# Router logits for the first three token groups moved from TensorE transposes and matmuls to VectorE multiply-reduce steps with streamed broadcast gate columns

A Trainium2 kernel in raw Bass, reviewed for correctness before it was run.

## The reference

~~~python
import numpy as np
import jax
import jax.numpy as jnp
def _softmax(x, axis=-1):
    return jax.nn.softmax(x, axis=axis)
def _gelu(x):
    return jax.nn.gelu(x, approximate=True)
def _silu(x):
    return jax.nn.silu(x)
def _sigmoid(x):
    return jax.nn.sigmoid(x)
def _layernorm(x, axis=-1, eps=1e-05):
    m = jnp.mean(x, axis=axis, keepdims=True)
    v = jnp.var(x, axis=axis, keepdims=True)
    return (x - m) / jnp.sqrt(v + eps)
def _scatter_add(tgt, idx, src, axis=0):
    return tgt.at[idx].add(src)
def _segment_sum(src, seg, n):
    return jax.ops.segment_sum(src, seg, n)
kernel_name = 'mk_adaln_ffn_d1_seqx_r4_1ecc4f'
def setup_inputs(seed: int=0):
    np.random.seed(seed)
    _w = jnp.asarray
    def _rec_inputs():
        import jax
        import jax.numpy as jnp
        _rk = jax.random.key(seed)
        x = 7.22e-05 + 1 * jax.random.normal(jax.random.fold_in(_rk, 1), (8, 256, 1024), jnp.float32)
        _lenS = 256 - jax.random.randint(jax.random.fold_in(_rk, 7), (8,), 0, max(1, 256 // 4) + 1, jnp.int32)
        _lenS2 = 256 - jax.random.randint(jax.random.fold_in(_rk, 8), (8,), 0, max(1, 256 // 4) + 1, jnp.int32)
        itok_B_2_6 = jax.random.randint(jax.random.fold_in(_rk, 11), (8,), 2, 7, jnp.int32)
        return (x, itok_B_2_6)
    x, itok_B_2_6 = _rec_inputs()
    def _L0_cond_setup():
        import jax, jax.numpy as jnp
        import numpy as np
        B, N, H, F = (4, 128, 1024, 2752)
        L, R, RANK = (1, 16, 16)
        SCALE = 0.5
        key = jax.random.key(seed)
        ks = jax.random.split(key, 12)
        nrm = lambda k, shape, fan: jax.random.normal(k, shape, jnp.float32) * fan ** (-0.5)
        inp = {'x': jax.random.normal(ks[0], (B, N, H), jnp.float32), 'W_gate': nrm(ks[1], (F, H), H), 'W_up': nrm(ks[2], (F, H), H), 'W_down': nrm(ks[3], (H, F), F), 'A_gate': nrm(ks[4], (L, R, RANK, H), H), 'B_gate': nrm(ks[5], (L, R, F, RANK), RANK), 'A_up': nrm(ks[6], (L, R, RANK, H), H), 'B_up': nrm(ks[7], (L, R, F, RANK), RANK), 'A_down': nrm(ks[8], (L, R, RANK, F), F), 'B_down': nrm(ks[9], (L, R, H, RANK), RANK), 'lora_indices': jax.random.randint(ks[10], (B,), 0, R), 'layer_idx': 0}
        return inp
    _L0_cond_all = _L0_cond_setup()
    _L0_cond_in = {k: v for k, v in _L0_cond_all.items() if k in ('W_gate', 'W_up', 'W_down', 'A_gate', 'B_gate', 'A_up', 'B_up', 'A_down', 'B_down')}
    del _L0_cond_all
    def _L0_ffn_setup():
        import jax, jax.numpy as jnp
        import numpy as np
        TOP_K = 2
        key = jax.random.key(seed)
        k0, k1, k2 = jax.random.split(key, 3)
        B, S, D, H, E = (4, 512, 1024, 1024, 8)
        sc = 1.0 / np.sqrt(D).astype(np.float32)
        x = jax.random.normal(k0, (B, S, D), dtype=jnp.float32)
        W_gate = jax.random.normal(k1, (D, E), dtype=jnp.float32) * sc
        b_gate = jnp.zeros((E,), dtype=jnp.float32)
        W_e = jax.random.normal(k2, (E, D, H), dtype=jnp.float32) * sc
        b_e = jnp.zeros((E, H), dtype=jnp.float32)
        return {'x': x, 'W_gate': W_gate, 'b_gate': b_gate, 'W_e': W_e, 'b_e': b_e}
    _L0_ffn_all = _L0_ffn_setup()
    _L0_ffn_in = {k: v for k, v in _L0_ffn_all.items() if k in ('W_gate', 'b_gate', 'W_e', 'b_e')}
    del _L0_ffn_all
    return {'x': x, 'itok_B_2_6': itok_B_2_6, 'L0_cond_W_gate': _L0_cond_in['W_gate'], 'L0_cond_W_up': _L0_cond_in['W_up'], 'L0_cond_W_down': _L0_cond_in['W_down'], 'L0_cond_A_gate': _L0_cond_in['A_gate'], 'L0_cond_B_gate': _L0_cond_in['B_gate'], 'L0_cond_A_up': _L0_cond_in['A_up'], 'L0_cond_B_up': _L0_cond_in['B_up'], 'L0_cond_A_down': _L0_cond_in['A_down'], 'L0_cond_B_down': _L0_cond_in['B_down'], 'L0_ffn_W_gate': _L0_ffn_in['W_gate'], 'L0_ffn_b_gate': _L0_ffn_in['b_gate'], 'L0_ffn_W_e': _L0_ffn_in['W_e'], 'L0_ffn_b_e': _L0_ffn_in['b_e']}
def reference(x, itok_B_2_6, L0_cond_W_gate, L0_cond_W_up, L0_cond_W_down, L0_cond_A_gate, L0_cond_B_gate, L0_cond_A_up, L0_cond_B_up, L0_cond_A_down, L0_cond_B_down, L0_ffn_W_gate, L0_ffn_b_gate, L0_ffn_W_e, L0_ffn_b_e):
    import jax
    import jax.numpy as jnp
    def _L0_cond_ref(x, W_gate, W_up, W_down, A_gate, B_gate, A_up, B_up, A_down, B_down, lora_indices, layer_idx):
        import jax, jax.numpy as jnp
        import numpy as np
        B, N, H, F = (4, 128, 1024, 2752)
        L, R, RANK = (1, 16, 16)
        SCALE = 0.5
        def lora_add(base, inp, A, B):
            Ab = A[layer_idx][lora_indices]
            Bb = B[layer_idx][lora_indices]
            t = jnp.einsum('bri,bni->bnr', Ab, inp)
            return base + jnp.einsum('bor,bnr->bno', Bb, t) * SCALE
        gate = lora_add(jnp.einsum('bnh,fh->bnf', x, W_gate), x, A_gate, B_gate)
        up = lora_add(jnp.einsum('bnh,fh->bnf', x, W_up), x, A_up, B_up)
        act = jax.nn.silu(gate) * up
        down = lora_add(jnp.einsum('bnf,hf->bnh', act, W_down), act, A_down, B_down)
        return down
    def _L0_ffn_ref(x, W_gate, b_gate, W_e, b_e):
        import jax, jax.numpy as jnp
        import numpy as np
        TOP_K = 2
        logits = x @ W_gate + b_gate
        _, top_idx = jax.lax.top_k(logits, TOP_K)
        y_all = jax.nn.relu(jnp.einsum('bsd,edh->bseh', x, W_e) + b_e)
        y = jnp.take_along_axis(y_all, top_idx[..., None], axis=2)
        return y.mean(axis=2)
    x = x + _L0_ffn_ref(_L0_cond_ref(x, L0_cond_W_gate, L0_cond_W_up, L0_cond_W_down, L0_cond_A_gate, L0_cond_B_gate, L0_cond_A_up, L0_cond_B_up, L0_cond_A_down, L0_cond_B_down, itok_B_2_6, 0), L0_ffn_W_gate, L0_ffn_b_gate, L0_ffn_W_e, L0_ffn_b_e)
    return x
_drawn_inputs = setup_inputs
def setup_inputs(seed=0):
    import zlib
    import numpy as np
    out = dict(_drawn_inputs(seed))
    spreads = {'L0_ffn_b_gate': (0.0, 0.1), 'L0_ffn_b_e': (0.0, 0.1)}
    factors = {}
    for name, (base, spread) in spreads.items():
        noise = np.random.default_rng([zlib.crc32(name.encode()), seed]).standard_normal(out[name].shape)
        drawn = base * np.exp(spread * noise) if base else spread * noise
        out[name] = jnp.asarray(drawn.astype(out[name].dtype))
    for name, factor in factors.items():
        out[name] = (out[name] * factor).astype(out[name].dtype)
    return out
~~~

## The kernel before

This version passed the check below.

Parts that the change does not touch are left out, as marked.

~~~python
from contextlib import ExitStack
import concourse.bass as bass
from concourse import mybir
F32 = mybir.dt.float32
F32R = mybir.dt.float32r
BF16 = mybir.dt.bfloat16
I32 = mybir.dt.int32
U32 = mybir.dt.uint32
ALU = mybir.AluOpType
ACT = mybir.ActivationFunctionType
AX = mybir.AxisListType
T = 2048
H = 1024
F = 2752
NG = 4
NC = 22
NU = 65
S2 = 43
NE = 8
NB = 39
NBP = 40
RW = 3
XAT = [S2 + 4, S2 + 7, S2 + 10, S2 + 13]
EARLY = {(0, 0): S2 + 3, (0, 1): S2 + 5, (0, 2): S2 + 7, (0, 3): S2 + 9, (0, 4): S2 + 15, (0, 5): S2 + 16,
         (0, 6): S2 + 17, (0, 7): S2 + 18, (1, 0): S2 + 19, (1, 1): S2 + 20, (1, 2): S2 + 21}
class Jobs:
    def __init__(self):
        self.jobs = []
    def add(self, key, fn, *args):
        self.jobs.append((key, len(self.jobs), fn, args))
    def run(self, eng):
        for _, _, fn, args in sorted(self.jobs, key=lambda j: j[:2]):
            fn(eng, *args)
def unit_gate(g, c):
    return g * NU + 2 * c
def unit_up(g, c):
    return g * NU + (2 * c + 1 if c < NC - 1 else 2 * c)
def unit_down(g, h, j):
    return g * NU + S2 + 11 * h + j
def piece_list():
    out = [("w", 0, 0)] + [("x", 0, i) for i in range(4)]
    for g in range(NG):
        for n in range(NU):
            if g + 1 < NG and n in XAT:
                out.append(("x", g + 1, XAT.index(n)))
            if g == NG - 1:
                out += [("e", e, k) for e, k in EARLY if EARLY[e, k] == n]
            if (g, n) != (0, 0):
                out.append(("w", g, n))
    for e in range(NE):
        for k in range(8):
            if (e, k) not in EARLY:
                out.append(("e", e, k))
    return out
def build(nc, xp, xn, wp, agu, bgu, bdn, itok, wgt, bg, we, be, cst_f, cst_i, ident_d, ut_d, out):
    pieces = piece_list()
    at = {p: i for i, p in enumerate(pieces)}
    LT = [(q, h, h) for q in range(12) for h in range(2)]
    LT += [(12 + t, 0, t % 2) for t in range(4)] + [(12 + t, 1, t % 2) for t in range(4)]
    LT_AT = {(q, h): m for m, (q, h, _) in enumerate(LT)}
    NP = len(pieces)
    ctx = ExitStack()
    with ctx:
        def sb(name, shape, dt):
            return ctx.enter_context(nc.sbuf_tensor(name, shape, dt))
        def sem(name):
            return ctx.enter_context(nc.semaphore(name))
        XO, AO = 0, 8192
        BO = AO + 21 * 1024 + 512
        LO = BO + 2 * 512
        LA = 38 * 32 + 96
        RN = LO + 2 * LA
        R = sb("R", [128, RN], F32R)
        ring = sb("ring", [128, RW * 2048], F32R)
        TT = sb("TT", [96, 3, 512], F32R)
        raw = sb("raw", [128, RW, 1024], F32)
        braw = sb("braw", [96, 2, 512], F32)
        araw = sb("araw", [128, 2, 608], F32)
        ybuf = sb("ybuf", [128, 4, 1024], F32)
        sbuf2 = sb("sbuf2", [128, 4, 512], F32)
        ytp = sb("ytp", [128, 1024], F32)
        ident = sb("ident", [128, 128], F32)
        ut = sb("ut", [128, 256], BF16)
        cf = sb("cf", [128, 352], F32)
        ci = sb("ci", [128, 32], F32)
        wg_s = sb("wg_s", [128, 8, 8], F32)
        bg_s = sb("bg_s", [128, 8], F32)
        Lg = sb("Lg", [128, 16, 8], F32)
        mx = sb("mx", [128, 16, 8], F32)
        mi = sb("mi", [128, 16, 8], U32)
        lorai = sb("lorai", [128, 8], I32)
        loraf = sb("loraf", [128, 8], F32)
        idx_a = sb("idx_a", [128, 8], U32)
        idx_b = sb("idx_b", [128, 8, NC], U32)
        idx_d = sb("idx_d", [128, 8, 2], U32)
        gidx = sb("gidx", [128, NBP], U32)
        sidx = sb("sidx", [128, NBP], U32)
# ... lines 98 to 102 left out
        PS = ctx.enter_context(nc.psum_tensor("PS", [128, 8, 512], F32))
        def x_t(part, k):
            return R[:, XO + part * 4096 + k * 512: XO + part * 4096 + (k + 1) * 512]
        def act_t(c, part):
            o = AO + c * 1024 + part * 512
            return R[:, o:o + 512]
        def b_t(slot):
            return R[0:96, BO + slot * 512: BO + (slot + 1) * 512]
        def a_t(b):
            return R[:, LO + b * LA: LO + (b + 1) * LA]
# ... lines 113 to 115 left out
        def s_w_t(e, k, part):
            o = (e % 2) * 16384 + k * 2048 + part * 1024
            return R[:, o:o + 1024]
        s_c = sem("s_c")
        s_cb = sem("s_cb")
        s_init = sem("s_init")
        s_idx = sem("s_idx")
        s_raw = [sem(f"s_raw{i}") for i in range(RW)]
        s_hi, s_lo = sem("s_hi"), sem("s_lo")
        s_pe = sem("s_pe")
        s_silu, s_a, s_ah = sem("s_silu"), sem("s_a"), sem("s_ah")
        s_act, s_u21 = sem("s_act"), sem("s_u21")
        s_braw = [sem("s_braw0"), sem("s_braw1")]
        s_bh, s_bl = sem("s_bh"), sem("s_bl")
        s_ar, s_lh, s_ll = sem("s_ar"), sem("s_lh"), sem("s_ll")
        s_t, s_th, s_tl = sem("s_t"), sem("s_th"), sem("s_tl")
        s_z = sem("s_z")
        s_ya, s_yd = sem("s_ya"), sem("s_yd")
        s_yst = sem("s_yst")
        s_lt, s_lc, s_lg, s_L = sem("s_lt"), sem("s_lc"), sem("s_lg"), sem("s_L")
        s_x0 = sem("s_x0")
        s_v = sem("s_v")
        s_m = sem("s_m")
        s_rk = sem("s_rk")
        s_oh, s_pm, s_meta = sem("s_oh"), sem("s_pm"), sem("s_meta")
        s_b0, s_bd, s_bias = sem("s_b0"), sem("s_bd"), sem("s_bias")
        s_gd = [sem(f"s_gd{i}") for i in range(3)]
        s_tp, s_tc, s_tlo = sem("s_tp"), sem("s_tc"), sem("s_tlo")
        s_blk, s_zr, s_sc = sem("s_blk"), sem("s_zr"), sem("s_sc")
        y_d = nc.dram_tensor("y_scratch", (T, H), F32).ap()
        tok1 = cf[:, 0:16]
        io8 = cf[:, 16:24]
        io40 = cf[:, 24:64]
        thr = cf[:, 64:80]
        tri = cf[:, 80:208]
        io128 = cf[:, 208:336]
        dump = cf[:, 336:337]
        ecol = cf[:, 337:338]
        cB = ci[:, 0:22]
        cD = ci[:, 22:24]
        block = ctx.enter_context(nc.Block())
        @block.sync
        def _(sp):
            def load(i):
                kind, a, b = pieces[i]
                if i >= RW:
                    sp.wait_ge(s_lo, i - RW + 1)
                if kind == "x":
                    src = xp[a * 4 + b]
                elif kind == "w":
                    src = wp[b]
                else:
                    src = we[a, b]
                sp.dma_start(raw[:, i % RW, :], src).then_inc(s_raw[i % RW], 16)
            load(0)
            load(1)
            sp.dma_start(lorai[:, :], itok.partition_broadcast(128)).then_inc(s_c, 16)
            sp.dma_start(ci[:, :], cst_i).then_inc(s_c, 16)
            load(2)
            for dst, src in ((ident[:, :], ident_d), (ut[:, :], ut_d), (cf[:, :], cst_f), (wg_s[:, :, :], wgt),
                             (bg_s[:, :], bg.partition_broadcast(128))):
                sp.dma_start(dst, src).then_inc(s_cb, 16)
            for i in range(RW, len(pieces)):
                load(i)
        pool = Jobs()
        def ioa(ap):
            return bass.IndirectOffsetOnAxis(ap=ap, axis=0)
        def gather_a(e, g):
            if g == 0:
                e.wait_ge(s_idx, 3)
            else:
                e.wait_ge(s_ll, 2 * g)
            for b in range(2):
                e.indirect_dma_start(out=araw[:, b, :], out_offset=None, in_=agu,
                                     in_offset=ioa(idx_a[:, 2 * g + b:2 * g + b + 1])).then_inc(s_ar, 16)
        def gather_b(e, g, i):
# ... lines 192 to 194 left out
            if i < NC:
                for b in range(2):
                    e.indirect_dma_start(out=braw[:, n % 2, b * 256:(b + 1) * 256], out_offset=None, in_=bgu,
                                         in_offset=ioa(idx_b[0:96, 2 * g + b, i:i + 1])).then_inc(s_braw[n % 2], 16)
            else:
                h, b = divmod(i - NC, 2)
                e.indirect_dma_start(out=braw[:, n % 2, :], out_offset=None, in_=bdn,
                                     in_offset=ioa(idx_d[0:96, 2 * g + b, h:h + 1])).then_inc(s_braw[n % 2], 16)
        def braw_value(n):
# ... lines 204 to 208 left out
        def store_y(e, g, h, t0, t1):
            e.wait_ge(s_ya, 4 * g + 2 * h + (t1 + 1) // 2)
            e.wait_ge(s_yd, 4 * g + 2 * h + t1 // 2)
            cols = slice(h * 512, (h + 1) * 512)
            e.dma_start(y_d[g * 512 + t0 * 128:g * 512 + t1 * 128, cols].rearrange("(t p) n -> p t n", p=128),
                        ybuf[:, t0:t1, cols]).then_inc(s_yst, 16)
        def copy_x(e, g):
            e.dma_start(out[g * 512:(g + 1) * 512, :], xn[g * 512:(g + 1) * 512, :]).then_inc(s_x0, 16)
            if g == 0:
                e.dma_start(out[T:T + 128, :], xn[0:128, :]).then_inc(s_x0, 16)
        for g in range(NG):
            pool.add(g * NU - 30, gather_a, g)
            for i in range(26):
                n = g * 26 + i
                p2 = n - 2
                pool.add(b_use(p2 // 26, p2 % 26) - 6 if n >= 2 else -20, gather_b, g, i)
            pool.add(g * NU + 10, lambda e, g=g: (e.wait_ge(s_pe, g * NU + 6), copy_x(e, g)))
            pool.add(g * NU + NU - 11, store_y, g, 0, 0, 4)
            if g < NG - 1:
                pool.add(g * NU + NU - 0.5, store_y, g, 1, 0, 4)
            else:
                for t in range(4):
                    pool.add(g * NU + NU - 0.5, store_y, g, 1, t, t + 1)
        def gather_y(e, b):
            if b == 0:
                e.wait_ge(s_yst, 16 * (2 * NG + 3))
                e.wait_ge(s_pm, 2)
                e.wait_ge(s_x0, 16 * (NG + 1))
                e.wait_ge(s_lt, 32)
            if b >= 3:
                e.wait_ge(s_tp, b - 2)
            e.indirect_dma_start(out=ybuf[:, b % 3, :], out_offset=None, in_=y_d,
                                 in_offset=ioa(gidx[:, b:b + 1])).then_inc(s_gd[b % 3], 16)
        def y_lo(e, b):
            e.wait_ge(s_tc, b + 1)
            e.tensor_tensor(ring_t(b % 2, 1), ytp[:, :], ring_t(b % 2, 0), ALU.subtract).then_inc(s_tlo, 1)
        def scatter(e, b):
            e.wait_ge(s_zr, b + 1)
            if b:
                e.wait_ge(s_sc, 16 * b)
            e.indirect_dma_start(out=out, out_offset=ioa(sidx[:, b:b + 1]),
                                 in_=sbuf2[:, 2 * (b % 2):2 * (b % 2) + 2, :].rearrange("p a n -> p (a n)"),
                                 in_offset=None, compute_op=ALU.add).then_inc(s_sc, 16)
        act = Jobs()
        dve = Jobs()
        def arrived(e, i):
            e.wait_ge(s_raw[i % RW], 16 * (i // RW + 1))
        def piece_dst(i, part):
# ... lines 257 to 260 left out
            if kind == "e":
                return s_w_t(a, b, part)
            return ring_t(a * NU + b, part)
        def early_after(e, k):
            j = 8 * e + k - 4
            return unit_down(NG - 1, 1, j) if j >= 0 else unit_up(NG - 1, NC - 1)
        def split_hi(e, i):
# ... lines 268 to 275 left out
            elif a > 0:
                e.wait_ge(s_pe, (a - 1) * NU + S2)
            e.activation(piece_dst(i, 0), raw[:, i % RW, :], ACT.Copy).then_inc(s_hi, 1)
        def split_lo(e, i):
            e.wait_ge(s_hi, i + 1)
# ... lines 281 to 294 left out
        def a_hi(e, g):
            e.wait_ge(s_ar, 32 * (g + 1))
            e.wait_ge(s_init, 1)
            if g:
                e.wait_ge(s_pe, unit_down(g - 1, 0, 1) + 1)
            for b in range(2):
                e.activation(grp(a_t(b), 0), araw[:, b, :].rearrange("p (q m) -> p q m", m=16),
                             ACT.Copy).then_inc(s_lh, 1)
        def a_lo(e, g):
            for b in range(2):
# ... lines 305 to 307 left out
        def b_hi(e, n):
            e.wait_ge(s_braw[n % 2], braw_value(n))
            if n >= 2:
                e.wait_ge(s_pe, b_use((n - 2) // 26, (n - 2) % 26) + 1)
            e.activation(b_t(n % 2), braw[:, n % 2, :], ACT.Copy).then_inc(s_bh, 1)
        def b_lo(e, n):
            e.wait_ge(s_bh, n + 1)
            m = b_t(n % 2)[32:64, :]
            e.tensor_tensor(m, braw[32:64, n % 2, :], m, ALU.subtract).then_inc(s_bl, 1)
        def t_hi(e, g):
            e.wait_ge(s_t, 2 * g + 1)
            for q in range(2):
                for r in range(2):
                    e.activation(TT[32 * r:32 * r + 32, q, :], PS[32 * q:32 * q + 32, 2, :], ACT.Copy,
                                 scale=0.5).then_inc(s_th, 1)
        def t_lo(e, g):
            e.wait_ge(s_th, 6 * g + 4)
            for q in range(2):
                e.scalar_tensor_tensor(out=TT[64:96, q, :], in0=PS[32 * q:32 * q + 32, 2, :], scalar=0.5,
                                       in1=TT[0:32, q, :], op0=ALU.mult, op1=ALU.subtract).then_inc(s_tl, 1)
        def td_hi(e, g):
            e.wait_ge(s_t, 2 * g + 2)
            for r in range(2):
                e.activation(TT[32 * r:32 * r + 32, 2, :], PS[0:32, 4, :], ACT.Copy, scale=0.5).then_inc(s_th, 1)
        def td_lo(e, g):
            e.wait_ge(s_th, 6 * g + 6)
            e.scalar_tensor_tensor(out=TT[64:96, 2, :], in0=PS[0:32, 4, :], scalar=0.5, in1=TT[0:32, 2, :],
                                   op0=ALU.mult, op1=ALU.subtract).then_inc(s_tl, 1)
        def silu(e, g, c):
            n = g * NC + c
            e.wait_ge(s_pe, unit_gate(g, c) + 1)
            if n >= 2:
                e.wait_ge(s_a, n - 1)
# ... lines 341 to 343 left out
            else:
                e.wait_ge(s_act, n)
                e.activation(sbuf2[0:64, c % 2, :], PS[0:64, bank, :], ACT.Silu).then_inc(s_silu, 1)
                e.activation(sbuf2[0:64, 2, :], PS[64:128, bank, :], ACT.Copy).then_inc(s_u21, 1)
        def gated(e, g, c):
            n = g * NC + c
# ... lines 350 to 352 left out
            if c < NC - 1:
                e.wait_ge(s_pe, unit_up(g, c) + 1)
                e.tensor_tensor(sbuf2[:, 2 + c % 2, :], sbuf2[:, c % 2, :], PS[:, 2 * (c % 2) + 1, :],
                                ALU.mult).then_inc(s_a, 1)
            else:
                e.wait_ge(s_u21, g + 1)
                e.tensor_tensor(sbuf2[0:64, 2 + c % 2, :], sbuf2[0:64, c % 2, :], sbuf2[0:64, 2, :],
                                ALU.mult).then_inc(s_a, 1)
        def act_hi(e, g, c):
            n = g * NC + c
            e.wait_ge(s_a, n + 1)
            p = 128 if c < NC - 1 else 64
            e.activation(act_t(c, 0)[0:p, :], sbuf2[0:p, 2 + c % 2, :], ACT.Copy).then_inc(s_ah, 1)
        def act_lo(e, g, c):
            n = g * NC + c
# ... lines 368 to 371 left out
                dst, p = act_t(c, 0)[64:128, :], 64
            e.tensor_tensor(dst, sbuf2[0:p, 2 + c % 2, :], act_t(c, 0)[0:p, :], ALU.subtract).then_inc(s_act, 1)
        def y_out(e, g, h, tt, s):
            if tt < 3:
                e.wait_ge(s_z, g * 6 + h * 3 + tt + 1)
            else:
                e.wait_ge(s_pe, unit_down(g, h, 10) + 1)
            if g and h == 0:
                e.wait_ge(s_yst, 32 * g)
                e.wait_ge(s_lt, 8 * g)
            dst = ybuf[:, tt, h * 512:(h + 1) * 512]
            if s is s_ya:
                e.activation(dst, PS[:, 4 * h + tt, :], ACT.Copy).then_inc(s, 1)
            else:
                e.tensor_copy(dst, PS[:, 4 * h + tt, :]).then_inc(s, 1)
        def lt_banks(q):
            return ((5, 6), 7) if q < 12 else ((0, 1), 2 + q % 4 // 2)
        def lt_copy(e, m):
            q, h, slot = LT[m]
            e.wait_ge(s_lt, m + 1)
            if m >= 2:
                e.wait_ge(s_lg, m - 1)
            e.activation(ytp[:, slot * 512:(slot + 1) * 512], PS[:, lt_banks(q)[0][slot], :], ACT.Copy).then_inc(s_lc, 1)
        def l_add(e, q):
            e.wait_ge(s_lg, LT_AT[q + 1, 1] + 1)
            if q == 0:
                e.wait_ge(s_cb, 80)
            col = 8 * (q % 4)
            n = 3 * (q // 2)
            e.tensor_tensor(Lg[:, q:q + 2, :],
                            PS[:, lt_banks(q)[1], col:col + 16].rearrange("p (a b) -> p a b", b=8),
                            bg_s[:, :].rearrange("p (o b) -> p o b", o=1).to_broadcast([128, 2, 8]),
                            ALU.add).then_inc(s_L, 1)
            e.wait_ge(s_L, n + 1)
            for t in range(2):
                m = e.max(mx[:, q + t, :], Lg[:, q + t, :])
            m.then_inc(s_L, 1)
            e.wait_ge(s_L, n + 2)
            for t in range(2):
                m = e.max_index(mi[:, q + t, :], mx[:, q + t, :], Lg[:, q + t, :])
            m.then_inc(s_L, 1)
        for g in range(NG):
            a_key = -4.0 if g == 0 else unit_down(g - 1, 0, 3)
            act.add(a_key, a_hi, g)
            dve.add(a_key, a_lo, g)
            act.add(g * NU - 0.25, t_hi, g)
            dve.add(g * NU - 0.24, t_lo, g)
            act.add(unit_down(g, 0, 0) + 0.6, td_hi, g)
            dve.add(unit_down(g, 0, 0) + 0.61, td_lo, g)
            for i in range(26):
                n = g * 26 + i
                key = -0.45 + 0.01 * n if n < 2 else b_use((n - 2) // 26, (n - 2) % 26) + 0.7
                act.add(key, b_hi, n)
                dve.add(key + 0.01, b_lo, n)
            for c in range(NC):
                act.add(unit_gate(g, c) + 0.1, silu, g, c)
                dve.add(unit_up(g, c) + 0.2, gated, g, c)
                act.add(unit_up(g, c) + 0.3, act_hi, g, c)
                dve.add(unit_up(g, c) + 0.4, act_lo, g, c)
            for h in range(2):
                for tt in range(4):
                    (dve if tt % 2 else act).add(unit_down(g, h, 10) + 0.2, y_out, g, h, tt, s_yd if tt % 2 else s_ya)
            for tt in range(4):
                q = 4 * g + tt
                if g < NG - 1:
                    for h in range(2):
                        act.add(unit_gate(g + 1, tt + 1) + 0.06, lt_copy, LT_AT[q, h])
                    if tt % 2:
                        dve.add(unit_up(g + 1, tt + 1) + 0.06, l_add, q - 1)
                else:
                    act.add(unit_down(g, 1, tt + 1) + 0.06, lt_copy, LT_AT[q, 0])
                    act.add(unit_down(g, 1, 10) + 0.2, lt_copy, LT_AT[q, 1])
                    if tt % 2:
                        dve.add(unit_down(g, 1, 10) + 0.3, l_add, q - 1)
        bias_raw = araw[:, :, :].rearrange("p b n -> p (b n)")[:, 0:1024]
        bias = R[:, 32768:33792]
        def load_bias(e):
            e.wait_ge(s_ll, 2 * NG)
            e.memset(bias_raw, 0.0).then_inc(s_b0, 1)
            e.wait_ge(s_b0, 1)
            e.dma_start(bias_raw[0:8, :], be).then_inc(s_bd, 16)
            e.dma_start(bias_raw[32:40, :], be).then_inc(s_bd, 16)
        def bias_hi(e):
            e.wait_ge(s_bd, 32)
            e.wait_ge(s_pe, NG * NU)
            e.activation(bias, bias_raw, ACT.Copy).then_inc(s_bias, 1)
        def bias_lo(e):
            e.wait_ge(s_bias, 1)
            e.tensor_tensor(bias[32:64, :], bias_raw[32:64, :], bias[32:64, :], ALU.subtract).then_inc(s_bias, 1)
        pool.add(NG * NU - 8, load_bias)
        act.add(NG * NU + 30, bias_hi)
        dve.add(NG * NU + 30, bias_lo)
        def blk_hi(e, b):
            e.wait_ge(s_tp, b + 1)
# ... lines 466 to 473 left out
            e.activation(ytp[:, :], tp, ACT.Copy)
            e.activation(ring_t(b % 2, 0), tp, ACT.Copy).then_inc(s_tc, 1)
        def blk_out(e, b):
            e.wait_ge(s_blk, b + 2)
            if b >= 2:
                e.wait_ge(s_sc, 16 * (b - 1))
            z = PS[:, 4 + 2 * (b % 2):6 + 2 * (b % 2), :]
            e.activation(sbuf2[:, 2 * (b % 2):2 * (b % 2) + 2, :], z, ACT.Relu, scale=0.5).then_inc(s_zr, 1)
        @block.gpsimd
        def _(e):
# ... lines 484 to 503 left out
        RT = ytp
        OB = ring[:, 0:1280].rearrange("p (q b) -> p q b", b=NBP)
        OR = ring[:, 1280:1280 + 4096].rearrange("p (q r) -> p q r", r=128)
        @block.vector
        def _(e):
# ... lines 509 to 515 left out
            link(e.scalar_tensor_tensor(out=idx_a[:, :], in0=loraf[:, :], scalar=128.0,
                                        in1=ci[:, 24:25].to_broadcast([128, 8]), op0=ALU.mult, op1=ALU.add))
            l3 = loraf[:, :].rearrange("p (b o) -> p b o", o=1)
            link(e.scalar_tensor_tensor(out=idx_b[:, :, :], in0=l3.to_broadcast([128, 8, NC]), scalar=352.0,
                                        in1=cB.rearrange("p (o c) -> p o c", o=1).to_broadcast([128, 8, NC]),
                                        op0=ALU.mult, op1=ALU.add))
            e.scalar_tensor_tensor(out=idx_d[:, :, :], in0=l3.to_broadcast([128, 8, 2]), scalar=32.0,
                                   in1=cD.rearrange("p (o c) -> p o c", o=1).to_broadcast([128, 8, 2]),
                                   op0=ALU.mult, op1=ALU.add).then_inc(s_idx, 3)
            dve.run(e)
            def bc(ap, shape):
                return ap.to_broadcast(shape)
            ids = mi[:, :, 0:2].rearrange("p t (s o) -> p s t o", o=1)
            oh = RT[:, 0:256].rearrange("p (s t e) -> p s t e", s=2, e=8)
            e.wait_ge(s_L, 24)
            link(e.tensor_tensor(oh, bc(io8.rearrange("p (a b e) -> p a b e", a=1, b=1), [128, 2, 16, 8]),
                                 bc(ids, [128, 2, 16, 8]), ALU.is_equal))
            e.tensor_tensor(msk[:, :, :], oh[:, 0], oh[:, 1], ALU.add).then_inc(s_m, 1)
            e.wait_ge(s_rk, 1)
            rk = PS[:, 0, 0:136].rearrange("p (t e) -> p t e", e=8)
            cmp1 = RT[:, 256:384].rearrange("p (e j) -> p e j", j=16)
            cmp2 = RT[:, 256:384].rearrange("p (e j) -> p e j", j=8)
            nb = RT[:, 384:392]
            cb, cbx = RT[:, 392:400], RT[:, 400:408]
# ... lines 540 to 542 left out
            link(e.tensor_tensor(cmp2, bc(nb.rearrange("p (o j) -> p o j", o=1), [128, 16, 8]),
                                 tri.rearrange("p (e j) -> p e j", j=8), ALU.mult))
            link(e.tensor_reduce(RT[:, 392:408], cmp2, AX.X, ALU.add))
            R2 = RT[:, 408:536].rearrange("p (t e) -> p t e", e=8)
            link(e.scalar_tensor_tensor(out=R2, in0=bc(cbx.rearrange("p (o e) -> p o e", o=1), [128, 16, 8]),
                                        scalar=128.0, in1=rk[:, 0:16, :], op0=ALU.mult, op1=ALU.add))
            link(e.tensor_tensor(oh, oh, bc(R2.rearrange("p (o t) e -> p o t e", o=1), [128, 2, 16, 8]), ALU.mult))
            with nc.allow_low_precision(reason="whole numbers under 2^13"):
                link(e.tensor_reduce(posi[:, 0, :].rearrange("p (s t) -> p s t", s=2), oh, AX.X, ALU.add))
# ... lines 552 to 557 left out
            e.tensor_tensor(OB4, OB4, bc(tok1.rearrange("p (a t b) -> p a t b", a=1, b=1), [128, 2, 16, NBP]),
                            ALU.mult).then_inc(s_oh, 1)
            for q in range(32):
                m = e.tensor_scalar(OR[:, q, :], io128, rf[:, q:q + 1], None, ALU.is_equal)
# ... lines 562 to 572 left out
            link(e.tensor_scalar(meta[:, 120:128], cb, 1.0, None, ALU.add))
            e.tensor_tensor(oE[:, :], eb, ecol.to_broadcast([128, NBP]), ALU.is_equal).then_inc(s_meta, 1)
            e.wait_ge(s_rk, 2)
            pm1, isz = RT[:, 712:752], RT[:, 752:792]
            PM = PS[:, 1, 0:NBP]
            e.tensor_scalar(gidx[:, :], PM, -1.0, 0.0, ALU.add, ALU.max).then_inc(s_pm, 1)
            e.tensor_scalar(pm1, PM, -1.0, None, ALU.add)
            link(e.tensor_scalar(isz, PM, 0.0, dump, ALU.is_equal, ALU.mult))
# ... lines 581 to 592 left out
        def _(e):
# ... lines 594 to 615 left out
            def first(g, c, q):
                n = g * NU + 2 * c + q
                bank = 2 * (c % 2) + q
                m0 = g * NC + c
                e.wait_ge(s_lo, at[("w", g, 2 * c + q)] + 1)
                if m0 >= 2:
                    if q == 0:
# ... lines 623 to 627 left out
                if c == 0 and g:
                    e.wait_ge(s_ya, 4 * g - 2)
                    e.wait_ge(s_yd, 4 * g - 2)
                w = [ring_t(n, 0), ring_t(n, 1)]
                for k in range(8):
                    sl = slice(k * 128, (k + 1) * 128)
                    if c == 0 and q == 0 and k % 2 == 0:
                        e.wait_ge(s_lo, at[("x", g, k // 2)] + 1)
                    e.matmul(PS[:, bank, :], w[0][:, sl], x_t(0, k), start=(k == 0), stop=False)
                    e.matmul(PS[:, bank, :], w[0][:, sl], x_t(1, k), start=False, stop=False)
# ... lines 638 to 649 left out
            def lora_down_in(g, c):
                e.wait_ge(s_act, g * NC + c + 1)
                if c == 0 and g:
                    e.wait_ge(s_ya, 4 * g)
                for part in range(2 if c < NC - 1 else 1):
                    for b in range(2):
                        m = e.matmul(PS[:, 4, b * 256:(b + 1) * 256], a_t(b)[:, (16 + c) * 32:(16 + c) * 32 + 128],
                                     act_t(c, part)[:, b * 256:(b + 1) * 256],
                                     start=(c == 0 and part == 0 and b == 0), stop=(c == NC - 1),
                                     skip_group_check=True)
                if c == NC - 1:
                    m.then_inc(s_t, 1)
            def down(g, h, j):
                n = unit_down(g, h, j)
                e.wait_ge(s_lo, at[("w", g, n - g * NU)] + 1)
                e.wait_ge(s_act, g * NC + 2 * j + 2 if h == 0 else g * NC + NC)
                if j == 0 and h == 0:
                    e.wait_ge(s_a, g * NC + NC - 1)
                    e.wait_ge(s_u21, g + 1)
                if j == 0 and h == 1:
                    e.wait_ge(s_tl, 3 * g + 3)
                    if g:
                        e.wait_ge(s_lc, 8 * g)
                        e.wait_ge(s_L, 6 * g)
                w = [ring_t(n, 0), ring_t(n, 1)]
                def part(tt, cc):
                    c = 2 * j + cc
                    o = PS[:, 4 * h + tt, :]
                    ts = slice(tt * 128, (tt + 1) * 128)
                    whi, wlo = (x[:, cc * 512:(cc + 1) * 512] for x in w)
                    if c < NC - 1:
                        return mm3(o, act_t(c, 0)[:, ts], act_t(c, 1)[:, ts], whi, wlo, start=(c == 0))
                    e.matmul(o, act_t(c, 0)[:, ts], whi, start=False, stop=False)
# ... lines 683 to 691 left out
                for tt in range(4):
                    if g == NG - 1 and h == 1:
                        if tt >= 2:
                            logit_turn(LT_AT[10 + tt, 1])
                        if tt >= 3:
                            logit_sum(LT_AT[9 + tt, 1])
                    part(tt, 0)
                    part(tt, 1)
                    nb_ = g * 26 + NC + 2 * h + tt // 2
                    e.matmul(PS[:, 4 * h + tt, :], TT[:, 2, tt * 128:(tt + 1) * 128], b_t(nb_ % 2),
                             start=False, stop=True).then_inc(s_z if tt < 3 else s_pe, 1)
            def logit_turn(m):
                q, h, slot = LT[m]
                g, tt = q // 4, q % 4
                if m == 0:
                    e.wait_ge(s_cb, 80)
                if m >= 2:
                    e.wait_ge(s_lc, m - 1)
                if g < NG - 1:
                    e.wait_ge(s_ya, 4 * (g + 1))
                    e.wait_ge(s_yd, 4 * (g + 1))
                else:
                    e.wait_ge(s_yd if tt % 2 else s_ya, 4 * g + 2 * h + tt // 2 + 1)
                for k in range(4):
                    i = e.transpose(PS[:, lt_banks(q)[0][slot], k * 128:(k + 1) * 128],
                                    ybuf[:, tt, h * 512 + k * 128:h * 512 + (k + 1) * 128], ident[:, :])
                i.then_inc(s_lt, 1)
            def logit_sum(m):
                q, h, slot = LT[m]
                e.wait_ge(s_lc, m + 1)
                if q and h == 0 and q <= 12 and q % 2 == 0:
                    e.wait_ge(s_L, 3 * (q // 2))
                col = 8 * (q % 4)
                for k in range(4):
                    i = e.matmul(PS[:, lt_banks(q)[1], col:col + 8],
                                 ytp[:, slot * 512 + k * 128:slot * 512 + (k + 1) * 128], wg_s[:, 4 * h + k, :],
                                 start=(k == 0 and h == 0 and q % 2 == 0), stop=(k == 3 and h == 1),
                                 skip_group_check=True)
                i.then_inc(s_lg, 1)
            for g in range(NG):
                for c in range(NC):
                    first(g, c, 0)
                    if g and 1 <= c <= 4:
                        for h in range(2):
                            logit_turn(LT_AT[4 * (g - 1) + c - 1, h])
                    if c:
                        lora_down_in(g, c - 1)
                    if c < NC - 1:
                        first(g, c, 1)
                    if g and 1 <= c <= 4:
                        for h in range(2):
                            logit_sum(LT_AT[4 * (g - 1) + c - 1, h])
                for h in range(2):
                    for j in range(11):
                        down(g, h, j)
                        if h == 0 and j == 0:
                            lora_down_in(g, NC - 1)
                        if g == NG - 1 and h == 1:
                            if 1 <= j <= 4:
                                logit_turn(LT_AT[11 + j, 0])
                            if 2 <= j <= 5:
                                logit_sum(LT_AT[10 + j, 0])
            last = [LT_AT[12 + t, 1] for t in range(4)]
            logit_turn(last[2])
            logit_sum(last[1])
            logit_turn(last[3])
            logit_sum(last[2])
            logit_sum(last[3])
            def keep_warm(n):
                for _ in range(n):
# ... lines 762 to 849 left out
def kernel(**inputs):
# ... lines 851 to 855 left out
    A = {k: np.asarray(v) for k, v in inputs.items()}
    x = A["x"].reshape(T, H)
    xp = x.reshape(4, 512, 4, 2, 128).transpose(0, 2, 4, 3, 1).reshape(16, 128, 1024)
    def first(w):
        n = w.shape[0] // 128
        return w.reshape(n, 128, 8, 128).transpose(0, 3, 2, 1).reshape(n, 128, 1024)
    wg, wu, wd = A["L0_cond_W_gate"], A["L0_cond_W_up"], A["L0_cond_W_down"]
    g21, u21 = first(wg[:2688]), first(wu[:2688])
    both = first(np.concatenate([wg[2688:], wu[2688:]], 0))
    wdt = wd.T
    wdt = np.concatenate([wdt, wdt[2688:]], 0)
    dn = wdt.reshape(11, 2, 128, 2, 512).transpose(3, 0, 2, 1, 4).reshape(22, 128, 1024)
    wp = np.concatenate([np.stack([g21, u21], 1).reshape(42, 128, 1024), both, dn], 0)
    ag, au, ad = (A["L0_cond_A_" + n][0] for n in ("gate", "up", "down"))
    agu = np.stack([ag, au], 1).reshape(16, 2, 16, 8, 128).transpose(0, 4, 3, 1, 2).reshape(16, 128, 256)
    adt = np.concatenate([ad, ad[:, :, 2688:]], 2)
    adt = adt.reshape(16, 16, 22, 128).transpose(0, 3, 2, 1).reshape(16, 128, 352)
    at_ = np.concatenate([agu, adt], 2).reshape(2048, 608)
    bgt, but, bdt = (A["L0_cond_B_" + n][0].transpose(0, 2, 1) for n in ("gate", "up", "down"))
    z = np.zeros((16, 16, 64), np.float32)
    bgt = np.concatenate([bgt, z], 2).reshape(16, 16, 22, 1, 128)
    but = np.concatenate([but[:, :, :2688], z, but[:, :, 2688:]], 2).reshape(16, 16, 22, 1, 128)
    bgu = np.concatenate([bgt, but], 3).reshape(16 * 16 * 22, 256)
    bdn = bdt.reshape(16 * 16 * 2, 512)
    wgt = A["L0_ffn_W_gate"].reshape(8, 128, 8).transpose(1, 0, 2)
    we = A["L0_ffn_W_e"].reshape(8, 8, 128, 1024)
    cf, ci, ident, ut = tables()
    arrays = {
        "xp": xp, "xn": x, "wp": wp, "agu": at_, "bgu": bgu, "bdn": bdn,
        "itok": A["itok_B_2_6"], "wgt": wgt, "bg": A["L0_ffn_b_gate"], "we": we, "be": A["L0_ffn_b_e"],
        "cst_f": cf, "cst_i": ci, "ident": ident, "ut": ut.astype(ml_dtypes.bfloat16),
    }
    arrays = {k: np.ascontiguousarray(v) for k, v in arrays.items()}
    nc = bacc.Bacc("TRN2", target_bir_lowering=False, num_devices=1, dynamic_dma_scratch_size=4096)
    args = [nc.dram_tensor(f"in_{k}", v.shape, mb.dt.from_np(v.dtype), kind="ExternalInput").ap()
            for k, v in arrays.items()]
    out = nc.dram_tensor("out_0", (T + 128, H), mb.dt.float32, kind="ExternalOutput").ap()
    build(nc, *args, out)
    r = run(nc, [{f"in_{k}": v for k, v in arrays.items()}], core_ids=[0])
    return r.results[0]["out_0"][:T].reshape(8, 256, 1024)
~~~

## The change

The gate logits of groups 0 to 2 no longer take TensorE time. While the next group's gate and up units run, VectorE takes the dot product of each y half-row with one broadcast column of W_gate, using 64 `tensor_tensor_reduce` steps per group. The column halves stream through the two halves of `ytp` on the SP queue, and the unwanted elementwise products go to the idle PSUM banks 5 to 7. Group 3 keeps the transpose-and-matmul path because its logits lie on the tail of the kernel.

~~~diff
--- before.py
+++ after.py
@@ -51,13 +51,12 @@
         for k in range(8):
             if (e, k) not in EARLY:
                 out.append(("e", e, k))
     return out
-def build(nc, xp, xn, wp, agu, bgu, bdn, itok, wgt, bg, we, be, cst_f, cst_i, ident_d, ut_d, out):
+def build(nc, xp, xn, wp, agu, bgu, bdn, itok, wgt, wgb, bg, we, be, cst_f, cst_i, ident_d, ut_d, out):
     pieces = piece_list()
     at = {p: i for i, p in enumerate(pieces)}
-    LT = [(q, h, h) for q in range(12) for h in range(2)]
-    LT += [(12 + t, 0, t % 2) for t in range(4)] + [(12 + t, 1, t % 2) for t in range(4)]
+    LT = [(12 + t, h, t % 2) for h in range(2) for t in range(4)]
     LT_AT = {(q, h): m for m, (q, h, _) in enumerate(LT)}
     NP = len(pieces)
     ctx = ExitStack()
     with ctx:
@@ -84,8 +83,9 @@
         cf = sb("cf", [128, 352], F32)
         ci = sb("ci", [128, 32], F32)
         wg_s = sb("wg_s", [128, 8, 8], F32)
         bg_s = sb("bg_s", [128, 8], F32)
+        Lp = sb("Lp", [128, 2, 4, 8], F32)
         Lg = sb("Lg", [128, 16, 8], F32)
         mx = sb("mx", [128, 16, 8], F32)
         mi = sb("mi", [128, 16, 8], U32)
         lorai = sb("lorai", [128, 8], I32)
@@ -132,8 +132,10 @@
         s_z = sem("s_z")
         s_ya, s_yd = sem("s_ya"), sem("s_yd")
         s_yst = sem("s_yst")
         s_lt, s_lc, s_lg, s_L = sem("s_lt"), sem("s_lc"), sem("s_lg"), sem("s_L")
+        s_wb = [sem("s_wb0"), sem("s_wb1")]
+        s_lm = sem("s_lm")
         s_x0 = sem("s_x0")
         s_v = sem("s_v")
         s_m = sem("s_m")
         s_rk = sem("s_rk")
@@ -153,8 +155,10 @@
         ecol = cf[:, 337:338]
         cB = ci[:, 0:22]
         cD = ci[:, 22:24]
         block = ctx.enter_context(nc.Block())
+        def logit_unit(o):
+            return 2 * (o // 3)
         @block.sync
         def _(sp):
             def load(i):
                 kind, a, b = pieces[i]
@@ -166,17 +170,32 @@
                     src = wp[b]
                 else:
                     src = we[a, b]
                 sp.dma_start(raw[:, i % RW, :], src).then_inc(s_raw[i % RW], 16)
+            def wb_before(n):
+                g, s = divmod(n, 16)
+                if s < 2:
+                    return "w", g, 55 + s
+                return "w", g + 1, logit_unit(4 * (s - 2) + 3) + 7
+            def load_wb(n):
+                if n >= 2:
+                    sp.wait_ge(s_lm, 4 * (n - 1))
+                sp.dma_start(ytp[:, (n % 2) * 512:(n % 2) * 512 + 512],
+                             wgb[n % 16].partition_broadcast(128)).then_inc(s_wb[n % 2], 16)
             load(0)
             load(1)
             sp.dma_start(lorai[:, :], itok.partition_broadcast(128)).then_inc(s_c, 16)
             sp.dma_start(ci[:, :], cst_i).then_inc(s_c, 16)
             load(2)
             for dst, src in ((ident[:, :], ident_d), (ut[:, :], ut_d), (cf[:, :], cst_f), (wg_s[:, :, :], wgt),
                              (bg_s[:, :], bg.partition_broadcast(128))):
                 sp.dma_start(dst, src).then_inc(s_cb, 16)
+            wb = {}
+            for n in range(48):
+                wb.setdefault(at[wb_before(n)], []).append(n)
             for i in range(RW, len(pieces)):
+                for n in wb.get(i, ()):
+                    load_wb(n)
                 load(i)
         pool = Jobs()
         def ioa(ap):
             return bass.IndirectOffsetOnAxis(ap=ap, axis=0)
@@ -233,9 +252,9 @@
             if b == 0:
                 e.wait_ge(s_yst, 16 * (2 * NG + 3))
                 e.wait_ge(s_pm, 2)
                 e.wait_ge(s_x0, 16 * (NG + 1))
-                e.wait_ge(s_lt, 32)
+                e.wait_ge(s_lt, 8)
             if b >= 3:
                 e.wait_ge(s_tp, b - 2)
             e.indirect_dma_start(out=ybuf[:, b % 3, :], out_offset=None, in_=y_d,
                                  in_offset=ioa(gidx[:, b:b + 1])).then_inc(s_gd[b % 3], 16)
@@ -377,40 +396,62 @@
             else:
                 e.wait_ge(s_pe, unit_down(g, h, 10) + 1)
             if g and h == 0:
                 e.wait_ge(s_yst, 32 * g)
-                e.wait_ge(s_lt, 8 * g)
+                e.wait_ge(s_lm, 64 * g)
             dst = ybuf[:, tt, h * 512:(h + 1) * 512]
             if s is s_ya:
                 e.activation(dst, PS[:, 4 * h + tt, :], ACT.Copy).then_inc(s, 1)
             else:
                 e.tensor_copy(dst, PS[:, 4 * h + tt, :]).then_inc(s, 1)
-        def lt_banks(q):
-            return ((5, 6), 7) if q < 12 else ((0, 1), 2 + q % 4 // 2)
         def lt_copy(e, m):
             q, h, slot = LT[m]
             e.wait_ge(s_lt, m + 1)
             if m >= 2:
                 e.wait_ge(s_lg, m - 1)
-            e.activation(ytp[:, slot * 512:(slot + 1) * 512], PS[:, lt_banks(q)[0][slot], :], ACT.Copy).then_inc(s_lc, 1)
+            e.activation(ytp[:, slot * 512:(slot + 1) * 512], PS[:, slot, :], ACT.Copy).then_inc(s_lc, 1)
+        def best(e, q, t, n):
+            e.wait_ge(s_L, n)
+            for r in range(q, q + t):
+                m = e.max(mx[:, r, :], Lg[:, r, :])
+            m.then_inc(s_L, 1)
+            e.wait_ge(s_L, n + 1)
+            for r in range(q, q + t):
+                m = e.max_index(mi[:, r, :], mx[:, r, :], Lg[:, r, :])
+            m.then_inc(s_L, 1)
+        def l_step(e, g, o):
+            s, tt = divmod(o, 4)
+            h, x = divmod(s, 8)
+            n = 64 * g + o
+            if o == 0:
+                e.wait_ge(s_ya, 4 * (g + 1))
+                e.wait_ge(s_yd, 4 * (g + 1))
+            if tt == 0:
+                e.wait_ge(s_wb[s % 2], 16 * (8 * g + s // 2 + 1))
+            if n >= 3:
+                e.wait_ge(s_lm, n - 2)
+            e.tensor_tensor_reduce(out=PS[:, 5 + n % 3, :], in0=ybuf[:, tt, h * 512:(h + 1) * 512],
+                                   in1=ytp[:, (s % 2) * 512:(s % 2) * 512 + 512], scale=1.0, scalar=0.0,
+                                   op0=ALU.mult, op1=ALU.add, accum_out=Lp[:, h, tt, x:x + 1]).then_inc(s_lm, 1)
+        def l_sum(e, g):
+            e.wait_ge(s_lm, 64 * (g + 1))
+            if g == 0:
+                e.wait_ge(s_cb, 80)
+            lg = Lg[:, 4 * g:4 * g + 4, :]
+            e.tensor_tensor(lg, Lp[:, 0], Lp[:, 1], ALU.add).then_inc(s_L, 1)
+            e.wait_ge(s_L, 4 * g + 1)
+            e.tensor_tensor(lg, lg, bg_s[:, :].rearrange("p (o b) -> p o b", o=1).to_broadcast([128, 4, 8]),
+                            ALU.add).then_inc(s_L, 1)
+            best(e, 4 * g, 4, 4 * g + 2)
         def l_add(e, q):
             e.wait_ge(s_lg, LT_AT[q + 1, 1] + 1)
-            if q == 0:
-                e.wait_ge(s_cb, 80)
+            n = 12 + 3 * ((q - 12) // 2)
             col = 8 * (q % 4)
-            n = 3 * (q // 2)
             e.tensor_tensor(Lg[:, q:q + 2, :],
-                            PS[:, lt_banks(q)[1], col:col + 16].rearrange("p (a b) -> p a b", b=8),
+                            PS[:, 2 + (q - 12) // 2, col:col + 16].rearrange("p (a b) -> p a b", b=8),
                             bg_s[:, :].rearrange("p (o b) -> p o b", o=1).to_broadcast([128, 2, 8]),
                             ALU.add).then_inc(s_L, 1)
-            e.wait_ge(s_L, n + 1)
-            for t in range(2):
-                m = e.max(mx[:, q + t, :], Lg[:, q + t, :])
-            m.then_inc(s_L, 1)
-            e.wait_ge(s_L, n + 2)
-            for t in range(2):
-                m = e.max_index(mi[:, q + t, :], mx[:, q + t, :], Lg[:, q + t, :])
-            m.then_inc(s_L, 1)
+            best(e, q, 2, n + 1)
         for g in range(NG):
             a_key = -4.0 if g == 0 else unit_down(g - 1, 0, 3)
             act.add(a_key, a_hi, g)
             dve.add(a_key, a_lo, g)
@@ -430,20 +471,17 @@
                 dve.add(unit_up(g, c) + 0.4, act_lo, g, c)
             for h in range(2):
                 for tt in range(4):
                     (dve if tt % 2 else act).add(unit_down(g, h, 10) + 0.2, y_out, g, h, tt, s_yd if tt % 2 else s_ya)
-            for tt in range(4):
-                q = 4 * g + tt
-                if g < NG - 1:
-                    for h in range(2):
-                        act.add(unit_gate(g + 1, tt + 1) + 0.06, lt_copy, LT_AT[q, h])
-                    if tt % 2:
-                        dve.add(unit_up(g + 1, tt + 1) + 0.06, l_add, q - 1)
-                else:
-                    act.add(unit_down(g, 1, tt + 1) + 0.06, lt_copy, LT_AT[q, 0])
-                    act.add(unit_down(g, 1, 10) + 0.2, lt_copy, LT_AT[q, 1])
-                    if tt % 2:
-                        dve.add(unit_down(g, 1, 10) + 0.3, l_add, q - 1)
+            if g < NG - 1:
+                for o in range(64):
+                    dve.add((g + 1) * NU + logit_unit(o) + 0.6, l_step, g, o)
+                dve.add((g + 1) * NU + logit_unit(63) + 0.65, l_sum, g)
+        for q in range(12, 16):
+            act.add(unit_down(NG - 1, 1, q - 11) + 0.06, lt_copy, LT_AT[q, 0])
+            act.add(unit_down(NG - 1, 1, 10) + 0.2, lt_copy, LT_AT[q, 1])
+            if q % 2:
+                dve.add(unit_down(NG - 1, 1, 10) + 0.3, l_add, q - 1)
         bias_raw = araw[:, :, :].rearrange("p b n -> p (b n)")[:, 0:1024]
         bias = R[:, 32768:33792]
         def load_bias(e):
             e.wait_ge(s_ll, 2 * NG)
@@ -526,9 +564,9 @@
             def bc(ap, shape):
                 return ap.to_broadcast(shape)
             ids = mi[:, :, 0:2].rearrange("p t (s o) -> p s t o", o=1)
             oh = RT[:, 0:256].rearrange("p (s t e) -> p s t e", s=2, e=8)
-            e.wait_ge(s_L, 24)
+            e.wait_ge(s_L, 18)
             link(e.tensor_tensor(oh, bc(io8.rearrange("p (a b e) -> p a b e", a=1, b=1), [128, 2, 16, 8]),
                                  bc(ids, [128, 2, 16, 8]), ALU.is_equal))
             e.tensor_tensor(msk[:, :, :], oh[:, 0], oh[:, 1], ALU.add).then_inc(s_m, 1)
             e.wait_ge(s_rk, 1)
@@ -668,10 +706,9 @@
                     e.wait_ge(s_u21, g + 1)
                 if j == 0 and h == 1:
                     e.wait_ge(s_tl, 3 * g + 3)
                     if g:
-                        e.wait_ge(s_lc, 8 * g)
-                        e.wait_ge(s_L, 6 * g)
+                        e.wait_ge(s_lm, 64 * g)
                 w = [ring_t(n, 0), ring_t(n, 1)]
                 def part(tt, cc):
                     c = 2 * j + cc
                     o = PS[:, 4 * h + tt, :]
@@ -701,47 +738,35 @@
                     e.matmul(PS[:, 4 * h + tt, :], TT[:, 2, tt * 128:(tt + 1) * 128], b_t(nb_ % 2),
                              start=False, stop=True).then_inc(s_z if tt < 3 else s_pe, 1)
             def logit_turn(m):
                 q, h, slot = LT[m]
-                g, tt = q // 4, q % 4
+                g, tt = NG - 1, q % 4
                 if m == 0:
                     e.wait_ge(s_cb, 80)
                 if m >= 2:
                     e.wait_ge(s_lc, m - 1)
-                if g < NG - 1:
-                    e.wait_ge(s_ya, 4 * (g + 1))
-                    e.wait_ge(s_yd, 4 * (g + 1))
-                else:
-                    e.wait_ge(s_yd if tt % 2 else s_ya, 4 * g + 2 * h + tt // 2 + 1)
+                e.wait_ge(s_yd if tt % 2 else s_ya, 4 * g + 2 * h + tt // 2 + 1)
                 for k in range(4):
-                    i = e.transpose(PS[:, lt_banks(q)[0][slot], k * 128:(k + 1) * 128],
+                    i = e.transpose(PS[:, slot, k * 128:(k + 1) * 128],
                                     ybuf[:, tt, h * 512 + k * 128:h * 512 + (k + 1) * 128], ident[:, :])
                 i.then_inc(s_lt, 1)
             def logit_sum(m):
                 q, h, slot = LT[m]
                 e.wait_ge(s_lc, m + 1)
-                if q and h == 0 and q <= 12 and q % 2 == 0:
-                    e.wait_ge(s_L, 3 * (q // 2))
                 col = 8 * (q % 4)
                 for k in range(4):
-                    i = e.matmul(PS[:, lt_banks(q)[1], col:col + 8],
+                    i = e.matmul(PS[:, 2 + (q - 12) // 2, col:col + 8],
                                  ytp[:, slot * 512 + k * 128:slot * 512 + (k + 1) * 128], wg_s[:, 4 * h + k, :],
                                  start=(k == 0 and h == 0 and q % 2 == 0), stop=(k == 3 and h == 1),
                                  skip_group_check=True)
                 i.then_inc(s_lg, 1)
             for g in range(NG):
                 for c in range(NC):
                     first(g, c, 0)
-                    if g and 1 <= c <= 4:
-                        for h in range(2):
-                            logit_turn(LT_AT[4 * (g - 1) + c - 1, h])
                     if c:
                         lora_down_in(g, c - 1)
                     if c < NC - 1:
                         first(g, c, 1)
-                    if g and 1 <= c <= 4:
-                        for h in range(2):
-                            logit_sum(LT_AT[4 * (g - 1) + c - 1, h])
                 for h in range(2):
                     for j in range(11):
                         down(g, h, j)
                         if h == 0 and j == 0:
@@ -877,13 +902,14 @@
     but = np.concatenate([but[:, :, :2688], z, but[:, :, 2688:]], 2).reshape(16, 16, 22, 1, 128)
     bgu = np.concatenate([bgt, but], 3).reshape(16 * 16 * 22, 256)
     bdn = bdt.reshape(16 * 16 * 2, 512)
     wgt = A["L0_ffn_W_gate"].reshape(8, 128, 8).transpose(1, 0, 2)
+    wgb = A["L0_ffn_W_gate"].reshape(2, 512, 8).transpose(0, 2, 1).reshape(16, 512)
     we = A["L0_ffn_W_e"].reshape(8, 8, 128, 1024)
     cf, ci, ident, ut = tables()
     arrays = {
         "xp": xp, "xn": x, "wp": wp, "agu": at_, "bgu": bgu, "bdn": bdn,
-        "itok": A["itok_B_2_6"], "wgt": wgt, "bg": A["L0_ffn_b_gate"], "we": we, "be": A["L0_ffn_b_e"],
+        "itok": A["itok_B_2_6"], "wgt": wgt, "wgb": wgb, "bg": A["L0_ffn_b_gate"], "we": we, "be": A["L0_ffn_b_e"],
         "cst_f": cf, "cst_i": ci, "ident": ident, "ut": ut.astype(ml_dtypes.bfloat16),
     }
     arrays = {k: np.ascontiguousarray(v) for k, v in arrays.items()}
     nc = bacc.Bacc("TRN2", target_bir_lowering=False, num_devices=1, dynamic_dma_scratch_size=4096)
~~~

## The check

The check is the build for the chip, then a run in the instruction-level simulator with its race detector on. The run must end, and the outputs must be finite and agree with the reference within bounds. The ways it can end:

A. it passes
B. a data race: two accesses to the same memory (SBUF, PSUM or DRAM) that nothing orders, a PSUM bank conflict among them
C. a semaphore race: a wait that different increments can meet, or an increment or clear that is not ordered with a wait and can change what the wait sees
D. deadlock or hang: instructions wait on each other for ever, whether the build finds the cycle, the simulator stops, or the run times out
E. NaN or inf turns up in an output or on the way
F. wrong values: finite, but they differ from the reference by more than the check allows
G. a read of memory that was never written or still holds another tile's data, or an access out of bounds
H. the build refuses the kernel: no space, an operand or instruction that the hardware rules do not allow, or a check of the builder such as low-precision accumulation
I. the chip stops the program with an error

## The review, before the run

**Semaphore counts**
- `s_lm` rises once per step, 64 per group and 192 in all. `y_out` and `down(g, 1, 0)` wait for `64*g`, which is every step of the previous group.
- `s_wb[s % 2]` is awaited at `16 * (8 * g + s // 2 + 1)`. With n = 16g+s this is 16·(n//2+1), so it is exact.
- `s_L` takes four increments per `l_sum`, giving 12. The two `l_add` calls start at n = 12 and n = 15 and take three each, giving 18. The final wait is 18.
- `LT` now has 8 entries, and `gather_y` waits for `s_lt` 8. `l_add` waits for `s_lg` 6 and 8, matching `LT_AT[13,1]` = 5 and `LT_AT[15,1]` = 7.

**ytp**
- SP refills slot n%2 after `s_lm >= 4*(n-1)`, so the four readers of load n-2 have finished. Loads n and n+2 of one slot never share a wait.
- Loads 0 and 1 have no wait, and no shown code touches `ytp` earlier.
- `lt_copy(0)` on ScalarE overwrites `ytp` in group 3. It waits on `s_lt`, which TensorE raises only after `down(3,1,0)` waited for `s_lm` 192. ScalarE also waited for 192 itself in `y_out(3,0,·)`.
- The later use as `RT` follows `s_L` 18, hence `s_lg` 8.

**ybuf**
- Step 0 waits for `s_ya` and `s_yd` at 4(g+1), so all eight evacuations are done.
- The next overwrite waits for both the stores and `s_lm`. The final gathers follow group 3's stores, which follow `s_lm` 192.

**PSUM**
- Banks 5 to 7 are junk targets. The previous group's evacuations are finished at step 0.
- The next TensorE writer waits for `s_lm` and begins with start=True. Other traffic meanwhile uses banks 0 to 3 and bank 4.
- Reuse of bank `5 + n % 3` waits for `s_lm >= n - 2`, which is completion of step n-3.
- In group 3, `logit_turn(0)` and `(1)` skip the `s_lc` wait. They still wait for `s_ya`/`s_yd` 13, which frees banks 0 and 1. The sums stay in banks 2 and 3 as before.

**Deadlock on the SP queue**
- This is the first place to suspect, because SP now waits on VectorE between weight loads. Write L' = `logit_unit(4(s-2)+3)`. Load s sits before unit L'+7 and waits for the step keyed L'+0.6.
- With a three-slot ring, VectorE work up to that key should need splits only to about unit L'+3. Units to L'+6 are already issued, so the wait resolves.
- In the other direction, load s needs the split of unit L'+3. The tight cases are s=5 (unit 13 before key 12.6) and s=8 (unit 21 before 20.6). Those splits should be keyed near n-3, about two units earlier.
- The split keys are in omitted lines, but the +7 offset fits them. The last such load is before unit 43, ahead of the x and early-expert pieces.
- `s < 2` loads sit before units 55 and 56. Their `s_lm` needs of 60 and 64 are met by units 38 and 42.

**Same-engine hazards**
- `l_sum` waits for all 64 accumulators, then waits on `s_L` before each dependent step. Its read of `Lp` is observed complete before the next group writes `Lp`.

**Layout and initialisation**
- `wgb` row h·8+x is half h of column x, and `l_step` decodes s the same way. Tokens are on partitions, so `Lg[:, 4g+tt]` matches old q.
- Every `Lp` cell is written once per group. The argument order in `build` and `arrays` agrees.
- `s_cb` 80 is still awaited before `bg_s`, `ident` and `wg_s` are read.

**Numerics**
- Products and sums are fp32 over two 512-element halves. Only a near-tie for second place could change, and that is unlikely.

**Build**
- The output is fp32 in PSUM, a 4-byte dtype, which the Trainium skill's "PSUM — Partial Sum Buffer" page requires of a VectorE write. Both inputs start at partition 0 in SBUF.
- `Lp` adds 256 bytes per partition. The listed tensors total about 216 KiB of 224 KiB, leaving roughly 3.5 KiB after a 4 KiB scratch for the omitted small tensors.

**Least trust:** `l_step`, for the legality of its `tensor_tensor_reduce` form, together with the SP placement in `wb_before`. An old logit count left in the omitted lines would hang the kernel.

A 0.78, B 0.05, C 0.01, D 0.06, E 0.01, F 0.03, G 0.01, H 0.04, I 0.01

Forecast: A

## The result

The version passed the check.

## Why

The check passed, so no wait hung, the race detector found nothing unordered, and the values were within bounds. The orders below come from the printed lines.

**SP queue against VectorE.** This is the riskiest part, because SP now blocks on `sp.wait_ge(s_lm, 4 * (n - 1))` between weight loads.
- Write L' = `logit_unit(4 * (s - 2) + 3)`. For s ≥ 2, load s sits before unit L'+7 and waits for a step keyed L'+0.6. Units up to L'+6 are already issued by then. VectorE can therefore reach that step if nothing before it needs unit L'+7.
- In the other direction, the preceding `load(i)` waits for the split of unit L'+3 (`i - RW + 1`, with RW = 3). The first step using load s is keyed L'+4.6, or L'+2.6 for s = 2, 5, 8, 11, 14. In every case the split of unit L'+3 must not depend on that step, and those five leave the least room.
- The split keys are left out, so the pass is what shows that they fit. A much smaller offset than `+ 7` could leave VectorE needing a weight behind the blocked load. A much larger one could make load s wait for splits that come after its own first use. Either would hang.

**The halves of `ytp`.** Load n refills half n%2 after `4 * (n - 1)` steps, which is the last reader of load n-2. A bound four lower could let the load overwrite a column still in use. For the hand-over to group 3, `lt_copy` on ScalarE follows `y_out`, which waited for `e.wait_ge(s_lm, 64 * g)`, that is 192.

**`ybuf`.** Step 0 waits for `s_ya` and `s_yd` at `4 * (g + 1)`, so all eight evacuations are finished. The next group's `y_out` waits for the stores and for all `64 * g` steps. If the old `s_lt` wait had stayed at `8 * g`, it would have hung: `s_lt` now ends at 8, and none of it rises before group 3's second down half.

**PSUM banks 5 to 7.** Reuse after three steps waits for `s_lm` at `n - 2`, which is step n-3 complete. TensorE returns to these banks in `down(g, 1, 0)` behind `e.wait_ge(s_lm, 64 * g)`. Without that wait, the last steps and the new accumulation would be ordered only indirectly: `l_sum` waits for all 64 steps, `td_lo` follows it on VectorE, and TensorE waits for `s_tl`.

**Counts.**
- `s_L`: 3 × 4 from `l_sum`, then 2 × 3 from `l_add`, giving the 18 awaited.
- `s_wb`: load n = 16g+s is load number n//2+1 of its half, which equals `8 * g + s // 2 + 1`.
- `s_lt`: eight turns, matching `gather_y`.

**Layout.** `wgb` row 8h+x holds half h of gate column x, and `divmod(s, 8)` decodes it the same way. Each `Lp` cell is written once per group. `l_sum` waits for all 64 steps before adding the two halves.

**Not settled.** The pass does not show how much slack the SP placement has, nor whether the change makes the kernel faster. No variant with another offset is shown: not run. The uses of these semaphores in the omitted lines are known only from the pass.

## On a chip

The Trainium skill's "DVE: scalar operands, raw-bit mode, write accounting and state across instructions" and "VectorE: DVE Perf Modes" pages treat an accumulator output as state read out by a second instruction. Nothing shown settles whether, on the chip, the increment on `tensor_tensor_reduce` always comes after `accum_out` has landed in `Lp`. Nothing shown gives a chip run or a time for the SP queue's new stalls.

## The review in hindsight

The forecast was right. The deciding step was working the SP queue in both directions: units to L'+6 issued before the blocked load, and the split of unit L'+3 needed before the load's first use. Together with exact totals for `s_lm`, `s_wb`, `s_L` and `s_lt`, that covered the main places where this change could break, apart from the split keys in the omitted lines.

One point is incomplete. The review says "The tight cases are s=5 (unit 13 before key 12.6) and s=8 (unit 21 before 20.6)". The same arithmetic also makes s = 2, 11 and 14 tight; for s = 2 it is unit 5 before key 4.6. The margin is the same in all five, so the conclusion stands.

The split keys were inferred as "keyed near n-3". The lines that set them are left out, so the review could not have closed that point, and it said so. The doubt over the legality of `tensor_tensor_reduce` with a PSUM output was settled by the build.

## What to carry to other kernels

When a load that waits on a consumer is put into a queue that also feeds that consumer, work the order out both ways: what the consumer needs before it can free the buffer, and what the queue must finish before it can issue the load. Do this for every residue of the schedule, because integer division makes some trips tighter than others. When work moves to another engine, follow each old semaphore to every wait on it, and recompute both the total and the buffer or bank that the wait protected.
